# A change to a kernel

A Trainium2 kernel in raw Bass. Each change is traced through the code before it is run; then its result is given, and at the end why.

## The inputs

The reference program's inputs, by name, type and shape:

~~~text
x: float32 [32, 128, 128]
ctx_1024: float32 [32, 128, 128]
mask_BxS2_fk1: float32 [32, 128]
L0_xattn_Wq: float32 [128, 128]
L0_xattn_bq: float32 [128]
L0_xattn_Wk: float32 [128, 128]
L0_xattn_bk: float32 [128]
L0_xattn_Wv: float32 [128, 128]
L0_xattn_bv: float32 [128]
L0_xattn_Wo: float32 [128, 128]
L0_xattn_bo: float32 [128]
L0_ffn_gate_w: float32 [32, 128]
L0_ffn_w1: float32 [32, 128, 96]
L0_ffn_w3: float32 [32, 128, 96]
L0_ffn_w2: float32 [32, 96, 128]
L0_ffn_e_bias: float32 [32]
L1_xattn_Wq: float32 [128, 1024]
L1_xattn_Wk: float32 [128, 1024]
L1_xattn_Wv: float32 [128, 1024]
L1_xattn_Wo: float32 [1024, 128]
L1_ffn_gate_w: float32 [128, 8]
L1_ffn_w1: float32 [8, 128, 64]
L1_ffn_w3: float32 [8, 128, 64]
L1_ffn_w2: float32 [8, 64, 128]
L1_ffn_ws1: float32 [128, 128]
L1_ffn_ws3: float32 [128, 128]
L1_ffn_ws2: float32 [128, 128]
~~~

## The kernel

This version passes the check below. Parts that the changes do not touch are left out, as marked.

~~~python
import concourse.bass as bass
from concourse import mybir
from contextlib import ExitStack
import math
import numpy as np
F32 = mybir.dt.float32
F32R = mybir.dt.float32r
F16 = mybir.dt.float16
I32 = mybir.dt.int32
U32 = mybir.dt.uint32
ACT = mybir.ActivationFunctionType
ALU = mybir.AluOpType
AX = mybir.AxisListType
B, S, D = 32, 128, 128
# ... lines 15 to 17 left out
GB = 4
G = B // GB
EPS = 1e-5
E0, I0, K0 = 32, 96, 4
E1, I1, K1, HS = 8, 64, 2, 128
TINY = 1e-37
LIFT = 64.0
LN_LIFT = math.log(LIFT)
# ... lines 26 to 43 stand in the diff
    lifted = LN_LIFT / scale
    def sb(name, shape, dt=F32):
        return mem.enter_context(nc.sbuf_tensor(f"{name}_a0", shape, dt))
    def sem(name):
        return mem.enter_context(nc.semaphore(f"{name}_a0"))
    ident = const["ident"]
    xhat = sb("xhat", [P, GB, D])
    stats, meanvar = sb("stats", [P, GB, 6]), sb("meanvar", [P, GB, 2])
    vareps, rstd = sb("vareps", [P, GB]), sb("rstd", [P, GB])
    x_hi, x_lo = sb("x_hi", [P, 512], F32R), sb("x_lo", [P, 512], F32R)
    c_hi, c_lo = sb("c_hi", [P, 512], F32R), sb("c_lo", [P, 512], F32R)
    q_hl, k_hl = sb("q_hl", [P, 2, 512], F16), sb("k_hl", [P, 2, 512], F16)
    q_pad, k_x = sb("q_pad", [P, NB0, 4, 4, 512], F16), sb("k_x", [P, NB0, 4, 512], F16)
    nothing, unit = sb("nothing", [1, 1536], F16), sb("unit", [1, 512], F16)
    v_hi, v_lo = sb("v_hi", [P, NB0, GB, H, D0 + 1], F16), sb("v_lo", [P, NB0, GB, H, D0 + 1], F16)
    negmax, negmax_t = sb("negmax", [P, 2, H]), sb("negmax_t", [H, 4, P], F16)
    probs = sb("probs", [P, NPR, 1024])
    p_hi, p_lo = sb("p_hi", [P, RING0, 1024], F16), sb("p_lo", [P, RING0, 1024], F16)
    rden, att, att_t = sb("rden", [P, H]), sb("att", [P, D]), sb("att_t", [P, D])
    narrow_q, narrow_k = dram
    T_BANK, M_BANK, PV, F_BANK = psum[:, 0:4, :], psum[:, 4:6, :], psum[:, 6, :], psum[:, 7, :]
    ATT_T, OUT = PV[:, 144:272], PV[:, 272:400]
    s_set, s_stats, s_mv, s_rstd, s_xhat = (sem(n) for n in ("set", "stats", "mv", "rstd", "xhat"))
    s_fill, s_hi, s_lo = sem("fill"), sem("hi"), sem("lo")
    s_spill_q, s_spill_k, s_spread = sem("spill_q"), sem("spill_k"), sem("spread")
    s_row = [sem(f"row_{n}") for n in range(4)]
    s_clear, s_unit = sem("clear"), sem("unit")
    s_mm, s_max, s_nmt_mm, s_nmt = sem("max_mm"), sem("max"), sem("nmt_mm"), sem("nmt")
    s_sc, s_exp_hi, s_plo, s_pv = sem("scores"), sem("exp_hi"), sem("p_lo"), sem("pv")
    s_rden, s_att, s_att_mm, s_att_t, s_out, s_x = (sem(n) for n in ("rden", "att", "att_mm", "att_t", "out", "x"))
# ... lines 74 to 93 stand in the diff
                        sp.dma_start(q_pad[32 * i + t:32 * i + 32:2, g % NB0, :, i, :], halves[i]).then_inc(s_spread, 16)
                others = q_pad[3:4, g % NB0, :, 1:4, :].rearrange("o r i n -> o r (i n)")
# ... lines 96 to 101 stand in the diff
                    sp.dma_start(k_x[t + 4 * skip::4, g % NB0, :, :], halves[t % 2, skip:32]).then_inc(s_spread, 16)
            def maxima_row(b):
                sp.wait_ge(s_nmt, b + 1)
# ... lines 105 to 110 stand in the diff
            for s in range(FIRST, LAST):
# ... lines 112 to 125 stand in the diff
                b, j = divmod(s, 2)
                tok = slice(b % GB * P, (b % GB + 1) * P)
                par = b // GB % NB0
                pe.wait_ge(s_row[b % 4], 16 * (b // 4 + 1))
                if s >= 2:
                    pe.wait_ge(s_exp_hi, s - 1)
                for r in (2 * j, 2 * j + 1):
                    last_ = nc.tensor.matmul(T_BANK[:, 2 * (s % 2) + r % 2, :], k_x[:, par, r, tok], q_pad[:, par, r, :, tok],
                                             start=True, stop=True)
                last_.then_inc(s_sc, 1)
            def maxima(s):
                b, j = divmod(s, 2)
                tok = slice(b % GB * P, (b % GB + 1) * P)
                par = b // GB % NB0
                if s == 0:
                    pe.wait_ge(s_unit, 16)
                if s % 8 == 0:
                    pe.wait_ge(s_spread, SPREADS * 16 * (s // 8 + 1))
                if s >= 1:
                    pe.wait_ge(s_max, s)
                for r in (2 * j, 2 * j + 1):
                    for i in range(4):
                        last_ = nc.tensor.matmul(M_BANK[:, r % 2, i * P:(i + 1) * P], q_pad[:, par, r, i, tok],
                                                 k_x[:, par, r, tok], start=True, stop=True)
                last_.then_inc(s_mm, 1)
            def transpose_maxima(b, s):
                pe.wait_ge(s_max, 2 * b + 2)
                if b:
                    pe.wait_ge(s_nmt, b)
                if n := fills_before(s):
                    pe.wait_ge(s_lo, n)
                nc.tensor.transpose(F_BANK[0:H, 0:P], negmax[:, b % 2, :], ident[:]).then_inc(s_nmt_mm, 1)
            def values(s):
# ... lines 159 to 165 stand in the diff
                for r in (2 * j, 2 * j + 1):
                    for i in range(4):
                        h = 4 * r + i
                        o = PV[:, h * (D0 + 1):(h + 1) * (D0 + 1)]
                        q = slice((4 * (r % 2) + i) * P, (4 * (r % 2) + i + 1) * P)
                        hi, lo = v_hi[:, par, b % GB, h, :], v_lo[:, par, b % GB, h, :]
                        nc.tensor.matmul(o, p_hi[:, s % RING0, q], hi, start=True, stop=False)
                        nc.tensor.matmul(o, p_hi[:, s % RING0, q], lo, start=False, stop=False)
                        last_ = nc.tensor.matmul(o, p_lo[:, s % RING0, q], hi, start=False, stop=True)
                last_.then_inc(s_pv, 1)
            def transpose_att(b):
                pe.wait_ge(s_att, b + 1)
                nc.tensor.transpose(ATT_T, att[:, :], ident[:]).then_inc(s_att_mm, 1)
            def project(b):
                pe.wait_ge(s_att_t, b + 1)
# ... lines 181 to 204 stand in the diff
                else:
                    w_hi, w_lo = w["wv"]
                    for t in range(GB):
                        o, tok = F_BANK[:, t * D:(t + 1) * D], slice(t * P, (t + 1) * P)
                        nc.tensor.matmul(o, c_hi[:, tok], w_hi[:, :], start=True, stop=False)
                        nc.tensor.matmul(o, c_hi[:, tok], w_lo[:, :], start=False, stop=False)
                        last_ = nc.tensor.matmul(o, c_lo[:, tok], w_hi[:, :], start=False, stop=True)
                last_.then_inc(s_fill, 1)
            for s in range(FIRST, LAST):
                even = s % 2 == 0
                if 0 <= s < NP:
                    scores(s)
                if even and 0 <= s - 3 < NP:
                    values(s - 3)
                if even and 0 <= s + LM0 - 2 < NP:
                    transpose_maxima((s + LM0 - 2) // 2, s)
                if 0 <= s + LM0 < NP:
                    maxima(s + LM0)
                if not even and 0 <= s - 5 < NP:
                    project((s - 5) // 2)
                if fill_of(s):
                    fill(s)
                if not even and 0 <= s - 3 < NP:
                    values(s - 3)
                if even and 0 <= s - 4 < NP:
                    transpose_att((s - 4) // 2)
# ... lines 231 to 243 stand in the diff
                        act.wait_ge(s_spill_k, 16 * g)
                    nc.scalar.activation((q_hl, k_hl)[m][:, 0, :], F_BANK, ACT.Identity,
                                         bias=w["bias"][:, m:m + 1]).then_inc(s_hi, 1)
                else:
                    if g >= NB0:
                        act.wait_ge(s_pv, 8 * (g - NB0) + 8)
                    nc.scalar.activation(v_hi[:, g % NB0, :, :, 0:D0].rearrange("p j h d -> p (j h) d"),
                                         F_BANK.rearrange("p (h d) -> p h d", d=D0), ACT.Copy).then_inc(s_hi, 1)
            act.wait_ge(s_set, 1)
            for s in range(FIRST, LAST):
                even = s % 2 == 0
                if not even and 0 <= s - 5 < NP:
# ... lines 256 to 259 left out
                    nc.scalar.activation(att_t[:, :], ATT_T, ACT.Copy).then_inc(s_att_t, 1)
                if 0 <= s < NP:
                    act.wait_ge(s_sc, s + 1)
# ... lines 263 to 269 left out
                if fill_of(s):
                    fill(s)
        @block.vector
        def _(dve):
            def statistics(g, t):
                if g == 1 and t == 0:
                    dve.wait_ge(const["s_rest"], 32)
                if g and t == 0:
                    dve.wait_ge(s_mv, g)
                last_ = nc.vector.bn_stats(stats[:, t, :], x_all[:, (g * GB + t) * D:(g * GB + t + 1) * D])
                if t == GB - 1:
                    last_.then_inc(s_stats, 1)
            def aggregate(g):
                dve.wait_ge(s_stats, g + 1)
                if g:
                    dve.wait_ge(s_xhat, g)
                for t in range(GB):
# ... lines 287 to 300 stand in the diff
                else:
                    last_ = nc.vector.tensor_tensor(
                        v_lo[:, g % NB0, :, :, 0:D0].rearrange("p j h d -> p (j h) d"),
                        F_BANK.rearrange("p (h d) -> p h d", d=D0),
                        v_hi[:, g % NB0, :, :, 0:D0].rearrange("p j h d -> p (j h) d"), ALU.subtract)
                last_.then_inc(s_lo, 1)
            def maxima(s):
# ... lines 308 to 311 left out
                nc.vector.tensor_reduce(negmax[:, b % 2, 8 * j:8 * j + 8], M_BANK.rearrange("p r (i k) -> p (r i) k", k=P),
                                        AX.X, ALU.max, negate=True).then_inc(s_max, 1)
            def turned_maxima(b):
# ... lines 315 to 317 left out
                nc.vector.tensor_single_scalar(negmax_t[:, b % 4, :], F_BANK[0:H, 0:P], lifted, ALU.add).then_inc(s_nmt, 1)
            def normalise(b):
# ... lines 320 to 325 left out
                nc.vector.tensor_tensor(att[:, :].rearrange("p (h d) -> p h d", d=D0), o[:, :, 0:D0],
                                        rden[:, :].unsqueeze(2).broadcast_to([P, H, D0]),
                                        ALU.mult).then_inc(s_att, 1)
            def add(b):
                dve.wait_ge(s_out, b + 1)
                x_b = x_all[:, b * D:(b + 1) * D]
                nc.vector.tensor_tensor(x_b, OUT, x_b, ALU.add).then_inc(s_x, 1)
# ... lines 333 to 343 stand in the diff
                if even and 0 <= s - 4 < NP:
                    normalise((s - 4) // 2)
                if even and 0 <= s + LM0 - 2 < NP:
                    turned_maxima((s + LM0 - 2) // 2)
                if not even and 0 <= s - 5 < NP:
                    add((s - 5) // 2)
                if 0 <= s + LM0 < NP:
# ... lines 351 to 358 stand in the diff
                    aggregate(1)
                g, at = divmod(s + 27, 8)
                if 2 <= g < G and at < GB:
                    statistics(g, at)
                if 2 <= g < G and at == GB:
                    aggregate(g)
        @block.gpsimd
        def _(pool):
            def deviation(g):
                pool.wait_ge(s_mv, g + 1)
                nc.gpsimd.tensor_tensor(vareps[:, :], meanvar[:, :, 1], const["eps"][:, :].broadcast_to([P, GB]),
                                        ALU.add).then_inc(s_rstd, 1)
                pool.wait_ge(s_rstd, 2 * g + 1)
                nc.gpsimd.tensor_tensor(rstd[:, :], vareps[:, :], const["power"][:, :].broadcast_to([P, GB]),
                                        ALU.pow).then_inc(s_rstd, 1)
# ... lines 374 to 380 stand in the diff
                    last_.then_inc(s_xhat, 1)
            deviation(0)
            for n in range(GB):
                normal(0, n)
            for s in range(FIRST, LAST):
# ... lines 386 to 394 left out
                if 0 <= s < NP:
# ... lines 396 to 400 left out
LM1 = 4
def work1(s):
# ... lines 403 to 420 left out
    if s % 2 == 0 and 0 <= s - 4 < 2 * B:
        head.append(("out", (s - 4) // 2))
    if s % 2 == 0 and 0 <= s + 2 < 2 * B:
        tail.append(("nmt", (s + 2) // 2))
    if 0 <= s - 2 < 2 * B:
        tail.append(("att", s - 2))
    for kind, lag in (("y", 13), ("l", 14), ("m", 17)):
# ... lines 428 to 431 left out
    g, at = divmod(s + 21, 8)
# ... lines 433 to 442 left out
def attention1(nc, mem, psum, x_all, const, w, rows_y, chosen, kept, gate, y, comb_t):
    NP = 2 * B
# ... lines 445 to 448 left out
    def sb(name, shape, dt=F32):
        return mem.enter_context(nc.sbuf_tensor(f"{name}_a1", shape, dt))
    def sem(name):
        return mem.enter_context(nc.semaphore(f"{name}_a1"))
    ident, sel, mask = const["ident"], w["sel"], const["mask"]
    keys, vals = kept
    xhat = sb("xhat", [P, GB, D])
    stats, meanvar = sb("stats", [P, GB, 6]), sb("meanvar", [P, GB, 2])
    vareps, invdev, rstd = sb("vareps", [P, GB]), sb("invdev", [P, GB]), sb("rstd", [P, GB])
    x_hi, x_lo = sb("x_hi", [P, 512], F16), sb("x_lo", [P, 512], F16)
# ... lines 459 to 466 left out
    T_BANK, M_BANK, PV = psum[:, 0:2, :], psum[:, 2:4, :], psum[:, 4:6, 0:4 * (HD + 1)]
    SHARED = [psum[:, 6 + n, :] for n in range(RING1)]
    s_set, s_stats, s_mv, s_var, s_rstd, s_xhat = (sem(n) for n in ("set", "stats", "mv", "var", "rstd", "xhat"))
    s_keys, s_vals = [sem(f"keys{n}") for n in range(2)], [sem(f"vals{n}") for n in range(2)]
    s_full, s_upper, s_free = ([sem(f"{n}{i}") for i in range(RING1)] for n in ("full", "upper", "free"))
    s_mm, s_max, s_sc, s_exp, s_pv = (sem(n) for n in ("max_mm", "max", "scores", "exp", "pv"))
    s_den, s_rden, s_att = sem("den"), sem("rden"), sem("att")
    s_fetch, s_add, s_whole = [sem(f"fetch{n}") for n in range(NF1)], sem("add"), sem("whole")
# ... lines 475 to 480 left out
    s_stats2, s_mv2, s_rstd2, s_xhat2, s_choice, s_comb = (
        sem(n) for n in ("stats2", "mv2", "rstd2", "xhat2", "choice", "comb"))
    def lane(part, i):
        return slice(part * 512 + i * P, part * 512 + (i + 1) * P)
    with nc.Block() as block:
        @block.sync
        def _(sp):
            for g in range(G):
                if g >= 2:
                    sp.wait_ge(s_sc, 8 * (g - 2) + 8)
# ... lines 491 to 498 left out
        def _(pe):
# ... lines 500 to 502 left out
            def scores(s):
# ... lines 504 to 508 left out
                for i in range(4):
                    ch = 4 * j + i
                    for hi_q, hi_k in ((True, True), (False, True), (True, False)):
                        for part in range(2):
                            rows = slice(64 * part, 64 * part + 64)
# ... lines 514 to 516 left out
                    for part in range(2):
                        rows = slice(64 * part, 64 * part + 64)
                        last_ = nc.tensor.matmul(T_BANK[:, part, i * P:(i + 1) * P], sel[rows, ch, :],
                                                 negmax_t[rows, b % 2, :], start=False, stop=True)
                last_.then_inc(s_sc, 1)
            def maxima(s):
# ... lines 523 to 527 left out
                if s:
                    pe.wait_ge(s_max, s)
                for i in range(4):
                    for part in range(2):
                        rows = slice(64 * part, 64 * part + 64)
# ... lines 533 to 535 left out
            def values(s):
# ... lines 537 to 541 left out
                if s:
                    pe.wait_ge(s_att, s)
# ... lines 544 to 549 left out
            def shared(item):
# ... lines 551 to 559 left out
                elif kind == "q":
                    await_free(("x", (n[0], 0)))
                    w_hi, w_lo = w["wq"]
# ... lines 563 to 583 left out
                elif kind == "nmt":
                    pe.wait_ge(s_max, 2 * n + 2)
                    last_ = nc.tensor.transpose(o[:, 0:P], negmax[:, n % 2, :], ident[:])
                elif kind == "att":
                    b, j = divmod(n, 2)
                    pe.wait_ge(s_att, n + 1)
# ... lines 590 to 612 left out
        def _(act):
            def exponentials(s):
                act.wait_ge(s_sc, s + 1)
# ... lines 616 to 619 left out
            def shared(item):
# ... lines 621 to 626 left out
                if kind == "x":
                    nc.scalar.activation(x_hi[:, :], o, ACT.Copy).then_inc(s_upper[bank], 1)
                elif kind == "q":
                    if n[0] >= 2:
                        act.wait_ge(s_sc, 8 * (n[0] - 2) + 8)
                    nc.scalar.activation(q_a[:, n[0] % 2, n[1], :], o, ACT.Copy).then_inc(s_upper[bank], 1)
                elif kind == "y":
                    nc.scalar.activation(y[0][:, n * 512:(n + 1) * 512], o, ACT.Copy).then_inc(s_upper[bank], 1)
# ... lines 635 to 645 left out
                elif kind == "nmt":
                    if n >= 2:
                        act.wait_ge(s_sc, 2 * (n - 2) + 2)
                    nc.scalar.activation(negmax_t[:, n % 2, :], o[:, 0:P], ACT.Copy).then_inc(s_free[bank], 1)
                else:
# ... lines 651 to 654 left out
                    nc.scalar.activation(att_t[:, 512 * j:512 * j + 512], o, ACT.Copy).then_inc(s_free[bank], 1)
# ... lines 656 to 663 left out
        def _(dve):
# ... lines 665 to 708 left out
            def maxima(s):
# ... lines 710 to 715 left out
                nc.vector.tensor_reduce(out, M_BANK.rearrange("p a (i k) -> p a i k", k=P), AX.X, ALU.max,
                                        negate=True).then_inc(s_max, 1)
            def attention_out(s):
# ... lines 719 to 729 left out
                nc.vector.tensor_tensor(dst, o[:, :, :, 0:HD], rden[:, :, :].unsqueeze(3).broadcast_to([P, 2, 4, HD]),
                                        ALU.mult).then_inc(s_att, 1)
# ... lines 732 to 806 left out
        def _(pool):
            def normal(g):
                pool.wait_ge(s_mv, g + 1)
                nc.gpsimd.tensor_tensor(vareps[:, :], meanvar[:, :, 1], const["eps"][:, :].broadcast_to([P, GB]),
                                        ALU.add).then_inc(s_var, 1)
                pool.wait_ge(s_var, g + 1)
                nc.gpsimd.tensor_tensor(invdev[:, :], vareps[:, :], const["power"][:, :].broadcast_to([P, GB]),
# ... lines 814 to 821 left out
                for t in range(GB):
                    last_ = nc.gpsimd.tensor_scalar(xhat[:, t, :], x_all[:, (g * GB + t) * D:(g * GB + t + 1) * D],
# ... lines 824 to 831 left out
            def normal2(g):
                pool.wait_ge(s_mv2, g + 1)
                nc.gpsimd.tensor_tensor(vareps2[:, :], meanvar2[:, :, 1], const["eps"][:, :].broadcast_to([P, GB]),
                                        ALU.add).then_inc(s_rstd2, 1)
                pool.wait_ge(s_rstd2, 2 * g + 1)
                nc.gpsimd.tensor_tensor(rstd2[:, :], vareps2[:, :], const["power"][:, :].broadcast_to([P, GB]),
# ... lines 838 to 842 left out
                for t in range(GB):
                    last_ = nc.gpsimd.tensor_scalar(xhat2[:, t, :], x_all[:, (g * GB + t) * D:(g * GB + t + 1) * D],
                                                    meanvar2[:, t, 0:1], rstd2[:, t:t + 1], ALU.subtract, ALU.mult)
                last_.then_inc(s_xhat2, 1)
            for b in range(GB + 1):
                for k in range(K0):
                    fetch(b, k)
            normal(0)
            for s in range(FIRST, LAST):
                g, at = divmod(s + 21, 8)
# ... lines 853 to 858 stand in the diff
                if s % 8 == 3 and 0 <= (s - 11) // 8 < G:
                    normal2((s - 11) // 8)
def plain_view(t):
    return t.bitcast(F32) if t.dtype == F32R else t
def layer0_weights(nc, mem, bank, const, w, raw, s_raw):
    s_mm, s_hi, s_lo = (mem.enter_context(nc.semaphore(n)) for n in ("turned", "split_hi", "split_lo"))
    with nc.Block() as block:
        split = [("wq", P), ("wk", P), ("wv", P), ("gate", E0)]
        @block.tensor
        def _(pe):
            pe.wait_ge(s_raw, 16 * 10)
            for n, (name, rows) in enumerate(split + [("wo", P)]):
                nc.tensor.transpose(bank[n][:, 0:rows], raw[name], const["ident"][0:rows, 0:rows]).then_inc(s_mm, 1)
            pe.wait_ge(s_hi, 5)
            nc.tensor.matmul(bank[5][0:1, 0:D], raw["bv"], w["wo"][:, :], start=True, stop=True).then_inc(s_mm, 1)
        @block.scalar
        def _(act):
            for n, (name, width) in enumerate(split):
                act.wait_ge(s_mm, n + 1)
                nc.scalar.activation(w[name][0][:, :], bank[n][:, 0:width], ACT.Copy).then_inc(s_hi, 1)
            act.wait_ge(s_mm, 5)
            nc.scalar.activation(w["wo"][:, :], bank[4][:, 0:P], ACT.Copy).then_inc(s_hi, 1)
        @block.vector
        def _(dve):
            for n, (name, width) in enumerate(split):
                dve.wait_ge(s_hi, n + 1)
                nc.vector.tensor_tensor(w[name][1][:, :], bank[n][:, 0:width], plain_view(w[name][0][:, :]),
                                        ALU.subtract).then_inc(s_lo, 1)
# ... lines 887 to 889 left out
STRIDE = B * S + TILE
TILES = B * S * K0 // TILE + E0
PAIRS = TILES // 2
REC = 4 * I0 + 2 * D
def experts0(nc, mem, psum, x_all, ctx_all, const, w, a, dram, chosen, later, kept, last):
    rows_x, rows_y = dram
    keys, vals = kept
    ident = const["ident"]
    def sb(name, shape, dt=F32):
        return mem.enter_context(nc.sbuf_tensor(f"{name}_x0", shape, dt))
    def sem(name):
        return mem.enter_context(nc.semaphore(f"{name}_x0"))
# ... lines 902 to 908 left out
    s_scatter, s_zero, s_late = [sem("scatter0"), sem("scatter1")], sem("zero"), sem("late")
    with ExitStack() as routing:
        def rt(name, shape, dt=F32):
            return routing.enter_context(nc.sbuf_tensor(f"{name}_r0", shape, dt))
        def rsem(name):
            return routing.enter_context(nc.semaphore(f"{name}_r0"))
# ... lines 915 to 925 left out
        xhat = rt("xhat", [P, GB, D])
        rows = rt("rows", [P, 2, GB, 2, D], F16)
# ... lines 928 to 934 left out
        slots, index = rt("slots", [P, GB, 8]), rt("index", [P, B, K0], U32)
# ... lines 936 to 944 left out
        s_stats, s_mv, s_rstd, s_xhat, s_hi, s_lo = (rsem(n) for n in ("stats", "mv", "rstd", "xhat", "hi", "lo"))
        s_turn, s_turned, s_logit, s_score, s_mark, s_sum, s_rank, s_placed, s_index = (
            rsem(n) for n in ("turn", "turned", "logit", "score", "mark", "sum", "rank", "placed", "index"))
# ... lines 948 to 960 left out
        c_hi, c_lo = rt("c_hi", [P, 512], F16), rt("c_lo", [P, 512], F16)
# ... lines 962 to 974 left out
        with nc.Block() as block:
# ... lines 976 to 1007 left out
            def _(pe):
# ... lines 1009 to 1041 left out
                def logits(g):
                    pe.wait_ge(s_lo, g + 1)
# ... lines 1044 to 1092 left out
            def _(act):
                def split(n, views):
                    src, hi, _ = views
                    act.wait_ge(s_raw[n], 16)
                    nc.scalar.activation(hi, src, ACT.Copy).then_inc(s_split, 1)
# ... lines 1098 to 1103 left out
                def upper_rows(g):
# ... lines 1105 to 1108 left out
                    nc.scalar.activation(rows[:, g % 2, :, 0, :], xhat[:, :, :], ACT.Copy).then_inc(s_hi, 1)
                def grades(g):
# ... lines 1111 to 1113 left out
                    nc.scalar.activation(turned[:, g % 2, :, :, :].rearrange("p t h n -> p (t h n)"), XT[g % 2][:, :],
                                         ACT.Copy).then_inc(s_turned, 1)
# ... lines 1116 to 1118 left out
                def keep(g, first, last):
                    for at in range(first, last):
# ... lines 1121 to 1123 left out
                        if kind == "c":
                            nc.scalar.activation(c_hi[:, :], o, ACT.Copy).then_inc(s_kv_hi, 1)
# ... lines 1126 to 1136 left out
                        else:
                            if g and n % 4 == 0:
                                act.wait_ge(s_k_out[n // 4], 16 * g)
                            nc.scalar.activation(k_out[:, n // 4, 0, n % 4, :], o, ACT.Copy).then_inc(s_kv_hi, 1)
                nc.scalar.activation(ident16[:, :], ident[:, :], ACT.Copy).then_inc(s_set, 1)
                masked(0)
                act.wait_ge(s_table, 32)
                nc.scalar.activation(half[:, :], table[:, 0:192], ACT.Copy).then_inc(s_set, 1)
# ... lines 1145 to 1166 left out
            def _(dve):
# ... lines 1168 to 1185 left out
                def normal(g):
                    dve.wait_ge(s_rstd, 2 * g + 2)
                    if g:
                        dve.wait_ge(s_lo, g)
# ... lines 1190 to 1194 left out
                def lower_rows(g):
                    dve.wait_ge(s_hi, g + 1)
                    nc.vector.tensor_tensor(rows[:, g % 2, :, 1, :], xhat[:, :, :], rows[:, g % 2, :, 0, :],
                                            ALU.subtract).then_inc(s_lo, 1)
                def choose(g):
# ... lines 1200 to 1225 left out
                    nc.vector.tensor_tensor(placed[:, :, :], RK[g % 2].rearrange("p (t e) -> p t e", e=E0),
                                            EBASE.unsqueeze(1).broadcast_to([P, GB, E0]), ALU.add).then_inc(s_placed, 1)
# ... lines 1228 to 1243 left out
                def split(n, views):
                    src, hi, lo = views
                    dve.wait_ge(s_split, n + 1)
                    nc.vector.tensor_tensor(lo, src, hi, ALU.subtract).then_inc(s_parted, 1)
                def lower(g, first, last):
                    for at in range(first, last):
# ... lines 1250 to 1252 left out
                        hi, lo = (c_hi[:, :], c_lo[:, :]) if kind == "c" else (k_out[:, n // 4, 0, n % 4, :], k_out[:, n // 4, 1, n % 4, :])
                        nc.vector.tensor_tensor(lo, o, hi, ALU.subtract).then_inc(s_kv_lo, 1)
# ... lines 1255 to 1286 left out
                nc.vector.tensor_copy(tiles16[:, :], tiles_col[:, :].broadcast_to([E0, P])).then_inc(s_listed, 1)
# ... lines 1288 to 1305 left out
            def _(pool):
                def reciprocal_deviation(g):
# ... lines 1308 to 1310 left out
                    nc.gpsimd.tensor_tensor(vareps[:, g % 2, :], meanvar[:, g % 2, :, 1],
                                            const["eps"][:, :].broadcast_to([P, GB]), ALU.add).then_inc(s_rstd, 1)
                    pool.wait_ge(s_rstd, 2 * g + 1)
                    nc.gpsimd.tensor_tensor(rstd[:, g % 2, :], vareps[:, g % 2, :],
                                            const["power"][:, :].broadcast_to([P, GB]), ALU.pow).then_inc(s_rstd, 1)
# ... lines 1316 to 1318 left out
                for g in range(G):
# ... lines 1320 to 1322 left out
                    pool.wait_ge(s_lo, g + 1)
                    for t in range(GB):
                        for k in range(K0):
                            nc.gpsimd.indirect_dma_start(
                                rows_x, bass.IndirectOffsetOnAxis(ap=index[:, g * GB + t, k:k + 1], axis=0),
                                rows[:, g % 2, t, :, :].rearrange("p h d -> p (h d)"), None).then_inc(s_scatter[g % 2], 16)
    LAG = 2
    with ExitStack() as tiles:
        def tl(name, shape, dt=F32):
            return tiles.enter_context(nc.sbuf_tensor(f"{name}_t0", shape, dt))
        def tsem(name):
            return tiles.enter_context(nc.semaphore(f"{name}_t0"))
# ... lines 1335 to 1349 left out
        with nc.Block() as block:
# ... lines 1351 to 1377 left out
            def _(pe):
# ... lines 1379 to 1391 left out
                def up(q):
# ... lines 1393 to 1397 left out
                    for bank, first, s_done, s_free in ((GT, 0, s_gate, s_silu), (UP, 2 * I0, s_up, s_hid)):
                        if q >= 2:
                            pe.wait_ge(s_free, q - 1)
                        for i in range(2):
                            o = bank[q % 2][0:I0, i * TILE:(i + 1) * TILE]
                            hi = record_flat[:, first:][:, bass.ds(at[q, i], I0)]
                            lo = record_flat[:, first + I0:][:, bass.ds(at[q, i], I0)]
# ... lines 1405 to 1408 left out
                def down(q):
# ... lines 1410 to 1412 left out
                    for i in range(2):
                        hi = record_flat[0:I0, 4 * I0:][:, bass.ds(at[q, i], D)]
                        lo = record_flat[0:I0, 4 * I0 + D:][:, bass.ds(at[q, i], D)]
# ... lines 1416 to 1433 left out
            def _(act):
                def finish(q):
# ... lines 1436 to 1438 left out
                    nc.scalar.activation(result[:, q % 2, :, :].rearrange("p i d -> p (i d)"), Y[q % 2][:, :],
                                         ACT.Copy).then_inc(s_result, 1)
# ... lines 1441 to 1443 left out
                for q in range(PAIRS + LAG + 1):
# ... lines 1445 to 1451 left out
                    if q % 4 == 2 and 8 <= q < 8 + 4 * len(uppers):
                        act.wait_ge(s_last, 16 * 8)
                        src, hi = uppers[q // 4 - 2]
                        nc.scalar.activation(hi, src, ACT.Copy).then_inc(s_last_hi, 1)
                    if q < PAIRS:
# ... lines 1457 to 1459 left out
                        nc.scalar.activation(h_hi[:, q % 3, :], hidden[:, q % 2, :], ACT.Copy).then_inc(s_hh, 1)
            @block.vector
            def _(dve):
# ... lines 1463 to 1469 left out
                for q in range(PAIRS):
# ... lines 1471 to 1478 left out
                    if q % 4 == 0 and 12 <= q < 12 + 4 * len(lowers):
                        dve.wait_ge(s_last_hi, q // 4 - 2)
                        src, hi = uppers[q // 4 - 3]
# ... lines 1482 to 1492 left out
WRING = 5
def ffn1(nc, mem, bank, x_all, w, y, comb_t, out):
    def sb(name, shape, dt=F32):
        return mem.enter_context(nc.sbuf_tensor(f"{name}_f1", shape, dt))
    def sem(name):
        return mem.enter_context(nc.semaphore(f"{name}_f1"))
    gate_act, hidden = sb("gate_act", [P, 2, 512]), sb("hidden", [P, 3, 512])
    weighted = sb("weighted", [P, 3, 512])
    w_hi, w_lo = sb("w_hi", [P, WRING, 512], F16), sb("w_lo", [P, WRING, 512], F16)
    s_g, s_silu, s_u, s_cm, s_a, s_wh, s_wl, s_y, s_x, s_hid = (
        sem(n) for n in ("gate_mm", "silu", "up_mm", "comb_mm", "weighed", "weighed_hi", "weighed_lo", "down", "x", "hid"))
    s_store = sem("store")
    GATE, UP, CB, YB = [bank[0], bank[1]], [bank[2], bank[3]], [bank[4], bank[5]], [bank[6], bank[7]]
    ROUTED = CHUNKS - 1
# ... lines 1507 to 1509 left out
    with nc.Block() as block:
        @block.tensor
        def _(pe):
            def up(n):
# ... lines 1514 to 1517 left out
                for (hi, lo), dst, done in ((w["w1"], GATE[n % 2], s_g), (w["w3"], UP[n % 2], s_u)):
# ... lines 1519 to 1522 left out
                    nc.tensor.matmul(dst, hi[:, a], y[1][:, cols], start=False, stop=True).then_inc(done, 1)
# ... lines 1524 to 1528 left out
            def down(n):
                g, k = units[n]
                hi, lo = w["w2"]
# ... lines 1532 to 1549 left out
        def _(act):
            def upper(n):
# ... lines 1552 to 1554 left out
                if k < ROUTED:
                    act.wait_ge(s_a, shares(n) + 1)
                    src = weighted[:, n % 3, :]
                else:
                    act.wait_ge(s_hid, n + 1)
                    src = hidden[:, n % 3, :]
                nc.scalar.activation(w_hi[:, n % WRING, :], src, ACT.Copy).then_inc(s_wh, 1)
# ... lines 1562 to 1570 left out
        def _(dve):
            def add(g):
                dve.wait_ge(s_y, CHUNKS * g + CHUNKS)
                rows = x_all[:, g * 512:(g + 1) * 512]
                nc.vector.tensor_tensor(rows, YB[g % 2], rows, ALU.add).then_inc(s_x, 1)
# ... lines 1576 to 1590 left out
        def _(pool):
            for n, (g, k) in enumerate(units):
                pool.wait_ge(s_wh, n + 1)
                src = weighted if k < ROUTED else hidden
# ... lines 1595 to 1597 left out
        def _(sp):
            for g in range(G):
                sp.wait_ge(s_x, g + 1)
                sp.dma_start(out[:, g * GB:(g + 1) * GB, :],
                             x_all[:, g * GB * D:(g + 1) * GB * D].rearrange("p (b d) -> p b d", d=D)).then_inc(s_store, 16)
            sp.wait_ge(s_store, 16 * G)
def program(nc, a, out, spill, lists, kept):
    with ExitStack() as mem:
        def sb(name, shape, dt=F32):
            return mem.enter_context(nc.sbuf_tensor(name, shape, dt))
        psum = mem.enter_context(nc.psum_tensor("psum", [P, 8, 512], F32))
        bank = [psum[:, i, :] for i in range(8)]
        x_all = sb("x_all", [P, B * D])
        ctx_all = sb("ctx_all", [P, B * D])
        const = {
            "ident": sb("ident", [P, P]), "power": sb("power", [P, 1]), "ones": sb("ones", [P, P]), "eps": sb("eps", [P, 1]),
            "mask": sb("mask", [P, B]), "unit": sb("unit", [P, H]),
# ... lines 1615 to 1617 left out
        chosen = {"row": sb("chosen_row", [P, B, K0], U32), "share": sb("chosen_share", [P, B, K0])}
        s_in, s_mk = (mem.enter_context(nc.semaphore(n)) for n in ("inputs", "mask_tr"))
        bo0 = sb("bo0", [P, D])
        const["s_power"] = mem.enter_context(nc.semaphore("power_set"))
        maskt = sb("mask_rows", [B, P])
        const["s_rest"] = mem.enter_context(nc.semaphore("inputs_rest"))
        s_raw = mem.enter_context(nc.semaphore("raw_in"))
        bias0 = sb("bias0", [P, 2])
        first = ExitStack()
        raw0 = {n: first.enter_context(nc.sbuf_tensor(f"raw_{n}", s, F32))[:, :]
                for n, s in (("wq", [P, P]), ("wk", [P, P]), ("wv", [P, P]), ("wo", [P, P]), ("gate", [E0, P]), ("bv", [P, 1]),
                             ("bo", [1, D]))}
        with nc.Block() as block:
            @block.sync
            def _(sp):
                def rows(t, first, last):
                    return t[:, first * D:last * D].rearrange("p (b d) -> p b d", d=D)
                x_rows, ctx_rows = a["x"].rearrange("b s d -> s b d"), a["ctx_1024"].rearrange("b s d -> s b d")
                sp.dma_start(rows(x_all, 0, GB), x_rows[:, 0:GB, :]).then_inc(s_in, 16)
                for dst, src in ((const["ident"][:, :], a["c_ident"]), (raw0["wq"], a["L0_xattn_Wq"]),
                                 (raw0["wk"], a["L0_xattn_Wk"]), (raw0["wv"], a["L0_xattn_Wv"]),
                                 (raw0["wo"], a["L0_xattn_Wo"]), (raw0["gate"], a["L0_ffn_gate_w"]),
                                 (raw0["bv"], a["L0_xattn_bv"].unsqueeze(1)), (raw0["bo"], a["L0_xattn_bo"].unsqueeze(0)),
                                 (bias0[:, 0:1], a["L0_xattn_bq"].unsqueeze(1)), (bias0[:, 1:2], a["L0_xattn_bk"].unsqueeze(1))):
                    sp.dma_start(dst, src).then_inc(s_raw, 16)
                for dst, src in ((rows(ctx_all, 0, GB), ctx_rows[:, 0:GB, :]), (maskt[:, :], a["mask_BxS2_fk1"]),
# ... lines 1644 to 1650 stand in the diff
                pe.wait_ge(s_in, 16 * 4)
                nc.tensor.transpose(bank[0][:, 0:B], maskt[:, :], const["ident"][0:B, 0:B]).then_inc(s_mk, 1)
            @block.vector
            def _(dve):
                nc.vector.memset(const["eps"][:, :], EPS)
                nc.vector.memset(const["unit"][:, :], 1.0)
# ... lines 1657 to 1660 left out
                nc.vector.memset(const["power"][:, :], -0.5).then_inc(const["s_power"], 1)
                dve.wait_ge(s_mk, 1)
                nc.vector.tensor_copy(const["mask"][:, :], bank[0][:, 0:B])
        with ExitStack() as scope:
            def sc(name, shape, dt=F32):
                return scope.enter_context(nc.sbuf_tensor(name, shape, dt))
# ... lines 1667 to 1673 stand in the diff
        last = {n: (at(f"{n}f_hi", [P, NF]), at(f"{n}f_lo", [P, NF])) for n in ("w1", "w3", "w2")}
        last |= {"gate": (at("gate1_hi", [P, E1]), at("gate1_lo", [P, E1])), "pick": at("pick1", [P, CHUNKS, P])}
        attending = ExitStack()
        later = {"wq": tuple(attending.enter_context(nc.sbuf_tensor(f"wq1_{n}", [P, H * D1], F16)) for n in ("hi", "lo")),
                 "wo": attending.enter_context(nc.sbuf_tensor("wo1", [P, H * D1 // P, D], F32)),
                 "sel": attending.enter_context(nc.sbuf_tensor("sel1", [P, 8, P], F16))}
        with ExitStack() as scope:
            experts0(nc, scope, psum, x_all, ctx_all, const, {"gate": gate0}, a, lists, chosen, later, kept, last)
        comb_t = attending.enter_context(nc.sbuf_tensor("comb_t", [P, B * S], F16))
        halves = ctx_all[:, :].bitcast(F16)
        y = halves[:, 0:B * S], halves[:, B * S:2 * B * S]
        with ExitStack() as scope:
            attention1(nc, scope, psum, x_all, const, later, lists[1], chosen, kept, last["gate"], y, comb_t)
        with ExitStack() as scope:
            ffn1(nc, scope, bank, x_all, last, y, comb_t, out.rearrange("b s d -> s b d"))
        attending.close()
def constants():
    f = np.float32
    ident = np.eye(P, dtype=f)
    rows = np.arange(P)
    sel1 = np.zeros((P, 8, P), f)
    for m in range(8):
        sel1[rows % 64 == m, m, :] = 1
# ... lines 1697 to 1702 left out
    route[:, 0:128] = rows[:, None] < rows[None, :]
# ... lines 1704 to 1713 left out
def kernel(**inputs):
# ... lines 1715 to 1720 left out
    out = nc.dram_tensor("out", (B, S, D), F32, kind="ExternalOutput").ap()
    spill = (nc.dram_tensor("narrow_q", (2, P, 2, 512), F16, kind="Internal").ap(),
             nc.dram_tensor("narrow_k", (2, P, 2, 512), F16, kind="Internal").ap())
    kept = (nc.dram_tensor("keys1", (G, 2, P, 2, 4, 512), F16, kind="Internal").ap(),
            nc.dram_tensor("values1", (G, 2, P, 2, H, D1 + 1), F32, kind="Internal").ap())
    lists = (nc.dram_tensor("rows_x", (E0 * STRIDE + TILE, 2 * D), F16, kind="Internal").ap(),
             nc.dram_tensor("rows_y", (TILES * TILE, D), F32, kind="Internal").ap())
# ... lines 1728 to 1730 left out
~~~

## The check

Each version is built for the chip and then run in the instruction-level simulator with its race detector on. The run must end, and the outputs must be finite and agree with the reference within bounds. A version can fail by a data race, a semaphore race, a deadlock, NaN or inf, wrong values, a read of memory that it has not written, or a refusal by the build. The simulator fills memory that was never written with NaN and refuses most reads of bytes that still belong to an earlier tile.

## Change 1, to the kernel above

~~~diff
--- before.py
+++ after.py
@@ -26,18 +26,21 @@
 NONE = -1e30
 LM0 = 6
 RING0 = 4
-FILL0 = 16
+FILL0 = 18
+ORDER0 = "ckxqv"
 NPR = 3
 NB0 = 3
 SPREADS = 13
 def fill_of(s):
     g, at = divmod(s + FILL0, 8)
     if at < 5 and 0 <= g < G:
-        return g, at
+        return g, ORDER0[at], 5 * g + at
     return None
+def fills_to(g, kind):
+    return 5 * g + ORDER0.index(kind) + 1
 def fills_before(s):
     return sum(1 for t in range(-FILL0, s) if fill_of(t))
-def attention0(nc, mem, psum, x_all, ctx_all, const, w, dram):
+def attention0(nc, mem, psum, x_all, ctx_all, const, w, dram, ctx_rows):
     NP = 2 * B
     FIRST, LAST = -FILL0, NP + 5
     scale = float(np.float32(1.0) / np.sqrt(np.float32(D0)))
@@ -74,20 +77,21 @@
     with nc.Block() as block:
         @block.sync
         def _(sp):
+            def late_context():
+                rest = ctx_all[:, GB * D:B * D].rearrange("p (b d) -> p b d", d=D)
+                sp.dma_start(rest, ctx_rows[:, GB:B, :]).then_inc(const["s_rest"], 16)
             def spill_queries(g):
-                sp.wait_ge(s_lo, 5 * g + 3)
+                sp.wait_ge(s_lo, fills_to(g, "q"))
+                sp.dma_start(narrow_q[g % 2], q_hl[:, :, :]).then_inc(s_spill_q, 16)
+            def spill_keys(g):
+                sp.wait_ge(s_lo, fills_to(g, "k"))
                 if g >= 2:
                     sp.wait_ge(s_spread, SPREADS * 16 * (g - 1))
-                sp.dma_start(narrow_q[g % 2], q_hl[:, :, :]).then_inc(s_spill_q, 16)
-            def spill_keys(g):
-                sp.wait_ge(s_lo, 5 * g + 4)
                 sp.dma_start(narrow_k[g % 2], k_hl[:, :, :]).then_inc(s_spill_k, 16)
             def spread_queries(g):
-                if g and g < NB0:
-                    sp.wait_ge(s_clear, g + 1)
+                if g < NB0:
+                    sp.wait_ge(s_clear, g + 2)
                 sp.wait_ge(s_spill_q, 16 * g + 16)
-                if g >= NB0:
-                    sp.wait_ge(s_sc, 8 * (g - NB0) + 8)
                 halves = narrow_q[g % 2].rearrange("(r i d) l n -> i (d l) r n", r=4, i=4)
                 for i in range(4):
                     for t in range(2):
@@ -96,6 +100,8 @@
                 sp.dma_start(others, nothing[:, :].unsqueeze(1).broadcast_to([1, 4, 1536])).then_inc(s_spread, 16)
             def spread_keys(g):
                 sp.wait_ge(s_spill_k, 16 * g + 16)
+                if g >= NB0:
+                    sp.wait_ge(s_sc, 8 * (g - NB0) + 8)
                 halves = narrow_k[g % 2].rearrange("(r p) l n -> l p r n", p=32)
                 for t in range(4):
                     skip = int(t == 3)
@@ -105,6 +111,7 @@
                 tok = slice(b % GB * P, (b % GB + 1) * P)
                 row = q_pad[3:4, b // GB % NB0, :, :, tok].rearrange("o r i n -> o (r i) n")
                 sp.dma_start(row, negmax_t[:, b % 4, :]).then_inc(s_row[b % 4], 16)
+            late_context()
             sp.wait_ge(s_clear, 1)
             sp.dma_start(k_x[3:4, :, :, :].rearrange("o b r n -> o (b r) n"),
                          unit[:, :].unsqueeze(1).broadcast_to([1, 4 * NB0, 512])).then_inc(s_unit, 16)
@@ -112,14 +119,13 @@
                 if s % 2 == 0 and 0 <= s + LM0 - 2 < NP:
                     maxima_row((s + LM0 - 2) // 2)
                 g, at = divmod(s + FILL0, 8)
+                if at == 1 and 0 <= g < G:
+                    spill_keys(g)
                 if at == 3 and 0 <= g < G:
                     spill_queries(g)
+                    spread_keys(g)
                 if at == 4 and 0 <= g < G:
-                    spill_keys(g)
-                if at == 5 and 0 <= g < G:
                     spread_queries(g)
-                if at == 6 and 0 <= g < G:
-                    spread_keys(g)
         @block.tensor
         def _(pe):
             def scores(s):
@@ -159,7 +165,7 @@
                 b, j = divmod(s, 2)
                 par = b // GB % NB0
                 if s % 8 == 0:
-                    pe.wait_ge(s_lo, 5 * (s // 8) + 5)
+                    pe.wait_ge(s_lo, fills_to(s // 8, "v"))
                 pe.wait_ge(s_plo, s + 1)
                 if j == 0 and b:
                     pe.wait_ge(s_x, b)
@@ -181,24 +187,23 @@
                 nc.tensor.matmul(OUT, att_t[:, :], w["wo"][:, :], start=True, stop=False)
                 nc.tensor.matmul(OUT, const["ones"][:, :], w["bo"][:, :], start=False, stop=True).then_inc(s_out, 1)
             def fill(s):
-                g, kind = fill_of(s)
-                n = 5 * g + kind
+                g, kind, n = fill_of(s)
                 if n:
                     pe.wait_ge(s_lo, n)
                 b = (s + LM0 - 2) // 2
                 if 0 <= b < B:
                     pe.wait_ge(s_nmt, b + 1)
-                if kind == 0:
+                if kind == "x":
                     pe.wait_ge(s_xhat, g + 1)
-                if kind == 1 and g == 1:
+                if kind == "c" and g == 1:
                     pe.wait_ge(const["s_rest"], 32)
-                if kind < 2:
+                if kind in "xc":
                     for t in range(GB):
-                        src = xhat[:, t, :] if kind == 0 else ctx_all[:, (g * GB + t) * D:(g * GB + t + 1) * D]
+                        src = xhat[:, t, :] if kind == "x" else ctx_all[:, (g * GB + t) * D:(g * GB + t + 1) * D]
                         last_ = nc.tensor.transpose(F_BANK[:, t * P:(t + 1) * P], src, ident[:])
-                elif kind < 4:
-                    w_hi, w_lo = w["wq" if kind == 2 else "wk"]
-                    m_hi, m_lo = (x_hi, x_lo) if kind == 2 else (c_hi, c_lo)
+                elif kind in "qk":
+                    w_hi, w_lo = w["wq" if kind == "q" else "wk"]
+                    m_hi, m_lo = (x_hi, x_lo) if kind == "q" else (c_hi, c_lo)
                     nc.tensor.matmul(F_BANK, w_hi[:, :], m_hi[:, :], start=True, stop=False)
                     nc.tensor.matmul(F_BANK, w_hi[:, :], m_lo[:, :], start=False, stop=False)
                     last_ = nc.tensor.matmul(F_BANK, w_lo[:, :], m_hi[:, :], start=False, stop=True)
@@ -231,13 +236,12 @@
         @block.scalar
         def _(act):
             def fill(s):
-                g, kind = fill_of(s)
-                n = 5 * g + kind
+                g, kind, n = fill_of(s)
                 act.wait_ge(s_fill, n + 1)
-                if kind < 2:
-                    nc.scalar.activation((x_hi if kind == 0 else c_hi)[:, :], F_BANK, ACT.Copy).then_inc(s_hi, 1)
-                elif kind < 4:
-                    m = kind - 2
+                if kind in "xc":
+                    nc.scalar.activation((x_hi if kind == "x" else c_hi)[:, :], F_BANK, ACT.Copy).then_inc(s_hi, 1)
+                elif kind in "qk":
+                    m = "qk".index(kind)
                     if g and m == 0:
                         act.wait_ge(s_spill_q, 16 * g)
                     if g and m == 1:
@@ -287,14 +291,13 @@
                     last_ = nc.vector.bn_aggr(meanvar[:, t, :], stats[:, t, :])
                 last_.then_inc(s_mv, 1)
             def lower(s):
-                g, kind = fill_of(s)
-                n = 5 * g + kind
+                g, kind, n = fill_of(s)
                 dve.wait_ge(s_hi, n + 1)
-                if kind < 2:
-                    hi, lo = (x_hi, x_lo) if kind == 0 else (c_hi, c_lo)
+                if kind in "xc":
+                    hi, lo = (x_hi, x_lo) if kind == "x" else (c_hi, c_lo)
                     last_ = nc.vector.tensor_tensor(lo[:, :], F_BANK, hi[:, :].bitcast(F32), ALU.subtract)
-                elif kind < 4:
-                    m = kind - 2
+                elif kind in "qk":
+                    m = "qk".index(kind)
                     t = (q_hl, k_hl)[m]
                     last_ = nc.vector.scalar_tensor_tensor(t[:, 1, :], F_BANK, w["bias"][:, m:m + 1], t[:, 0, :],
                                                            ALU.add, ALU.subtract)
@@ -333,11 +336,10 @@
             for n in range(GB):
                 statistics(0, n)
             aggregate(0)
-            nc.vector.memset(nothing[:, :], 0.0)
-            nc.vector.memset(unit[:, :], 1.0)
-            nc.vector.memset(q_pad[:, 0, :, :, :], 0.0).then_inc(s_clear, 1)
             nc.vector.memset(v_lo[:, :, :, :, D0], 0.0)
             nc.vector.memset(v_hi[:, :, :, :, D0], 1.0).then_inc(s_set, 1)
+            nc.vector.memset(nothing[:, :], 0.0)
+            nc.vector.memset(unit[:, :], 1.0).then_inc(s_clear, 1)
             dve.wait_ge(s_set, 1)
             for s in range(FIRST, LAST):
                 even = s % 2 == 0
@@ -351,8 +353,8 @@
                     maxima(s + LM0)
                 if fill_of(s):
                     lower(s)
-                if s in (-15, -13):
-                    nc.vector.memset(q_pad[:, (1 if s == -15 else 2), :, :, :], 0.0).then_inc(s_clear, 1)
+                if s in (-18, -14, -12):
+                    nc.vector.memset(q_pad[:, (-18, -14, -12).index(s), :, :, :], 0.0).then_inc(s_clear, 1)
                 if s == -12:
                     for n in range(GB):
                         statistics(1, n)
@@ -374,7 +376,7 @@
             def normal(g, t):
                 pool.wait_ge(s_rstd, 2 * g + 2)
                 if g:
-                    pool.wait_ge(s_fill, 5 * (g - 1) + 1)
+                    pool.wait_ge(s_fill, fills_to(g - 1, "x"))
                 last_ = nc.gpsimd.tensor_scalar(xhat[:, t, :], x_all[:, (g * GB + t) * D:(g * GB + t + 1) * D],
                                                 meanvar[:, t, 0:1], rstd[:, t:t + 1], ALU.subtract, ALU.mult)
                 if t == GB - 1:
@@ -853,6 +855,10 @@
                 if 1 <= g < G:
                     for k in (0, 1) if at % 2 == 0 else (2, 3):
                         if g * GB + at // 2 > GB:
+                            if k % 2 == 0 and 0 <= s - 1 < NP:
+                                pool.wait_ge(s_max, min(s + LM1, NP))
+                            elif 0 <= s - 1 < NP:
+                                pool.wait_ge(s_att, s)
                             fetch(g * GB + at // 2, k)
                 if s % 8 == 5 and 1 <= (s + 11) // 8 < G:
                     normal((s + 11) // 8)
@@ -1644,7 +1650,6 @@
                                  (const["low_comb1"][:, :], a["c_low_comb1"])):
                     sp.dma_start(dst, src).then_inc(s_in, 16)
                 sp.dma_start(rows(x_all, GB, B), x_rows[:, GB:B, :]).then_inc(const["s_rest"], 16)
-                sp.dma_start(rows(ctx_all, GB, B), ctx_rows[:, GB:B, :]).then_inc(const["s_rest"], 16)
             @block.tensor
             def _(pe):
                 pe.wait_ge(s_raw, 16 * 10)
@@ -1667,7 +1672,7 @@
             w = {n: (sc(f"{n}0_hi", [P, P], F32R), sc(f"{n}0_lo", [P, P], F32R)) for n in ("wq", "wk", "wv")}
             w |= {"wo": sc("wo0", [P, D]), "bias": bias0, "bo": bo0, "gate": gate0}
             layer0_weights(nc, scope, bank, const, w, raw0, s_raw)
-            attention0(nc, scope, psum, x_all, ctx_all, const, w, spill)
+            attention0(nc, scope, psum, x_all, ctx_all, const, w, spill, a["ctx_1024"].rearrange("b s d -> s b d"))
         first.close()
         def at(name, shape, dt=F16):
             return mem.enter_context(nc.sbuf_tensor(name, shape, dt))
~~~

### Trace

1. Hunks in diff order.
- `FILL0` goes 16 to 18, `ORDER0 = "ckxqv"`, and `fill_of` returns (g, kind, n). `fills_to` is new, and `attention0` takes `ctx_rows`.
- SP: `late_context` loads the rest of `ctx_all` and increments `s_rest`. The key spill comes before the query spill. The `s_spread` wait moves into `spill_keys`, the `s_sc` wait moves into `spread_keys`, and the `s_clear` threshold becomes g+2. The slots are at==1, 3, 4.
- PE, ACT and DVE: kinds by letter; F_BANK, x_hi/x_lo, c_hi/c_lo, q_hl, k_hl.
- DVE: memset order; `q_pad` slots 0, 1, 2 cleared at s = -18, -14, -12.
- Pool: `s_fill` threshold through `fills_to(g - 1, "x")`.
- attention1 Pool: waits on `s_max` and `s_att` before `fetch`.
- program: the second `s_rest` DMA is removed, and the call gains an argument.

2. Fill schedule. `divmod(s + 18, 8)` gives g=0 at s=-18..-14 (c,k,x,q,v), g=1 at -10..-6, g=2 at -2..2 and g=7 at 38..42. n = 5g+at runs 0..39 without a gap. `fills_to`: c 5g+1, k 5g+2, x 5g+3, q 5g+4, v 5g+5. PE waits `s_lo >= n`, ACT `s_fill >= n+1` and DVE `s_hi >= n+1`, so F_BANK passes PE, ACT, DVE, PE. The k fill reads c_hi/c_lo from the fill before it, and v reads them at n=4; c of the next group waits `s_lo` 5. The q fill follows x. These chains close.

3. Is group 0 of `ctx_all` present when c comes first? The first block's PE waits `s_in` 64. That covers x, ctx group 0, maskt and low_comb1, four DMAs, so the bytes are there before attention0.

4. `s_rest`. x rest gives 16 in the first block and `late_context` gives 16 here, total 32. Both consumers, `statistics(1, 0)` and PE's c fill of g=1, wait for 32, which is the whole total. No partial threshold is printed, so the shared semaphore is sound. The DMA casts nothing (both sides F32) and writes columns from GB*D on, while PE's c(0) reads columns before that.

5. `s_clear`. The unit memset gives 1, then q_pad slots 0, 1, 2 give 2, 3, 4. `spread_queries(g)` for g=0,1,2 waits 2, 3, 4. The `nothing` memset comes before the unit memset on DVE's FIFO. The k_x unit row waits 1. The counts agree.

6. Pool `normal(g)` overwrites xhat after `s_fill >= 5(g-1)+3`, which is the x transpose of g-1: n=2 gives count 3 for g=1. This matches.

7. Moved slot waits. q_pad slot g%3 for g>=3 needs scores of group g-3 finished. `spread_keys(g)` at at==3 waits `s_sc >= 8(g-3)+8`, and `spread_queries(g)` follows it on SP at at==4. Example g=3: `s_sc >= 8` at s=9, and scores(7) belongs to s=7, so there is no cycle. Is narrow_q still guarded? `spill_keys(g)` comes first in SP order and waits `s_spread >= 208(g-1)`, which is meant to cover both scratch tensors.

8. The question is whether the `s_spread` thresholds still name definite DMAs. Each group adds 8+1 query DMAs and 4 key DMAs, 13*16 = 208. PE's `maxima` waits `s_spread, SPREADS * 16 * (s // 8 + 1)`: 208 for group 0, at loop s=-6. That is sound only if group 1's spreads cannot be issued before group 0's have all landed.

SP before the change, FILL0=16: spreads of group 1 at at==5,6, s=-3,-2. SP ran `maxima_row(0)` at s=-4, waiting `s_nmt >= 1`. This needs `s_max >= 2`, which needs maxima(0), which waited for 208. So group 0 had landed before group 1 was issued.

SP after the change: `spread_keys(0)` s=-15, `spread_queries(0)` s=-14, `spill_keys(1)` s=-9, `spill_queries(1)` and `spread_keys(1)` s=-7, `spread_queries(1)` s=-6. The first `maxima_row` is still at s=-4. The ordering step now comes after group 1's spreads.

9. Could another wait order them? `spill_keys(1)` waits `s_lo >= 7`, with no `s_spread` wait because g<2. `spill_queries(1)` waits `s_lo >= 9`. `spread_keys(1)` waits `s_spill_k >= 32`, and g<NB0 skips `s_sc`. `spread_queries(1)` waits `s_clear >= 3` and `s_spill_q >= 32`. The fills behind `s_lo` 9 are PE work up to s=-7, which reads xhat, ctx_all and weights, with ACT and DVE partners. ACT's q_hl and k_hl reuse waits on spills only. None depends on `s_spread`. So `spread_keys(1)` can be in flight while PE stands at `s_spread >= 208`, and its four DMAs can add up to 64 toward that count.

By count alone, a total of 208 can then be made without one group-0 query DMA. DMA completion is not FIFO on one issuing queue. The Trainium skill's DMA page warns of such sharing: two DMAs in flight on one semaphore let the later one fill the count. The wait can be met by different increments.

10. A middle trip. Group 3: `spread_keys(3)` at s=9, after `maxima_row(6)` at s=8. That row needs maxima stages through 13, group 1. The `s_sc >= 8` wait proves no more. Group 2's spreads (s=1,2) are unproven, and PE waits 624 for group 2 at s=10. The fault repeats. In the last trip, group 7 has no successor, but group 6's wait at s=42 meets `spread_keys(7)` at s=41.

11. Is a cycle possible? `spill_keys(2)` at s=-1 waits `s_spread >= 208`, and all 13 group-0 DMAs were issued long before. `maxima_row` waits concern stages PE reaches without later SP work. No deadlock appears.

12. attention1. `s_max >= min(s + 4, 64)` names maxima through stage s+3, issued at s-1. `s_att >= s` needs stage s-1, whose inputs are older fetches. b is about (s+21)/2, far ahead. Most consumer lines are left out. Nothing printed closes a cycle.

13. Weighing. Indices, counts, F_BANK hand-over and slot reuse hold. What does not hold is the ordering of group g+1 spreads behind completion of group g, lost when the spreads moved above the `maxima_row` wait. The first meeting point is PE's `s_spread >= 208` with `spread_keys(1)` unordered. The missing order exists on every schedule, even if the data happen to land in time. The forecast is a semaphore race on `s_spread`.

Verdict before the run: it fails with a semaphore race (chance of passing: 8 in 100).

### Result

The version failed with a semaphore race.

~~~text
SemaphoreRace: SP (I-177) increments semaphore 118:spread_a0 from 208 to 224 and is not ordered after PE (I-437)'s wait for it >= 208, which can be met by SP (I-160) (incremented it to 64), SP (I-163) (incremented it to 80), SP (I-164) (incremented it to 96), SP (I-165) (incremented it to 112), SP (I-166) (incremented it to 128), SP (I-167) (incremented it to 144), SP (I-168) (incremented it to 160), SP (I-169) (incremented it to 176), SP (I-170) (incremented it to 192), SP (I-171) (incremented it to 208) and also by SP (I-163) (incremented it to 80), SP (I-164) (incremented it to 96), SP (I-165) (incremented it to 112), SP (I-166) (incremented it to 128), SP (I-167) (incremented it to 144), SP (I-168) (incremented it to 160), SP (I-169) (incremented it to 176), SP (I-170) (incremented it to 192), SP (I-171) (incremented it to 208) and this update: on hardware the wait may pass after eit
~~~

## Trying a fix

Steps 8 and 9 found this: PE (I-437) waits `s_spread` >= 208, and SP (I-177), taking it from 208 to 224, is unordered. A repair must order each group's spreads after the previous group's 13 increments; `spread_keys`, the first of them, is the place.

~~~diff
--- before.py
+++ after.py
@@ -100,4 +100,6 @@
                 sp.dma_start(others, nothing[:, :].unsqueeze(1).broadcast_to([1, 4, 1536])).then_inc(s_spread, 16)
             def spread_keys(g):
+                if g:
+                    sp.wait_ge(s_spread, SPREADS * 16 * g)
                 sp.wait_ge(s_spill_k, 16 * g + 16)
                 if g >= NB0:
~~~

Every increment of group g now follows a wait for 208 * g, so it comes after all increments that PE's wait for group g-1 counts; `spread_queries(g)` inherits this by SP's program order. The 13 DMAs awaited are already issued and their completion needs no later SP work, so no cycle appears. The key and query order stays. The remaining risk is a second fault hidden by the first, perhaps in left-out lines or the new `fetch` waits. Chance of passing: 84 in 100.

The patched version passed the check.

The run confirms that the added wait in `spread_keys` removes the race; the patched version was not run on a chip. It cures the fault. SP's later work queues behind the wait. `spill_keys(g)` could have taken the same threshold, holding the key and query spills as well. The word "must" in the try is too strict: one semaphore for even groups and one for odd groups, with `spill_keys(g)` waiting for group g-2 on its own one, would also remove the race. No run tested the other hunks alone.

## Why change 1 failed

A later increment is safe when it is ordered after the wait, or after the increments that the wait counted; it races only when ordered after neither. I-177 is ordered after neither, since the message lists a set that meets the wait with it and without I-160. Before the change `maxima_row(0)` stood ahead of group 1's spreads; after it they are issued at s=-7 and s=-6, ahead of that row at s=-4.

The trace in hindsight. Steps 8 and 9 decided it, and they hold. In the message's example the missing DMA is I-160, which took the count to 64: the last of group 0's four key spreads. Step 10's recurrence recounts correctly (624 at s=10, `spread_keys(7)` at s=41), though the message shows only the first trip. Step 12 rested on left-out consumer lines; the patched version keeps those fetch waits and passes, so the check raises no fault there, nor over step 11's cycle or the counts of steps 3 to 6. The runs showed no second fault.

To carry over. When a change issues a group's DMAs earlier, find the wait that used to hold them behind the previous group's wait on the same cumulative semaphore, and check that it, or another wait for the previous group's increments, still comes first in the issuing queue.
